# A change to a kernel

A Trainium2 kernel in raw Bass. Each change is traced through the code before it is run; then its result is given, and at the end why.

## The inputs

The reference program's inputs, by name, type and shape:

~~~text
dense_ctx: float32 [1024, 16]
ids: int32 [1024, 32]
tbl_0: float32 [1000, 16]
tbl_1: float32 [1250, 16]
tbl_2: float32 [1000, 16]
tbl_3: float32 [125000, 16]
tbl_4: float32 [1250, 16]
tbl_5: float32 [125000, 16]
tbl_6: float32 [1000, 16]
tbl_7: float32 [1250, 16]
tbl_8: float32 [1250, 16]
tbl_9: float32 [125000, 16]
tbl_10: float32 [12500, 16]
tbl_11: float32 [12500, 16]
tbl_12: float32 [125000, 16]
tbl_13: float32 [1250, 16]
tbl_14: float32 [125000, 16]
tbl_15: float32 [125000, 16]
tbl_16: float32 [12500, 16]
tbl_17: float32 [1250, 16]
tbl_18: float32 [1000, 16]
tbl_19: float32 [12500, 16]
tbl_20: float32 [12500, 16]
tbl_21: float32 [1250, 16]
tbl_22: float32 [1000, 16]
tbl_23: float32 [1250, 16]
tbl_24: float32 [1000, 16]
tbl_25: float32 [1250, 16]
tbl_26: float32 [1000, 16]
tbl_27: float32 [1250, 16]
tbl_28: float32 [12500, 16]
tbl_29: float32 [1250, 16]
tbl_30: float32 [1000, 16]
tbl_31: float32 [1250, 16]
W_top1: float32 [208, 512]
b_top1: float32 [512]
W_top2: float32 [512, 256]
b_top2: float32 [256]
W_top3: float32 [256, 1]
L0_rec_W0: float32 [32, 32, 64]
L0_rec_W1: float32 [32, 64, 64]
L0_rec_W2: float32 [32, 64, 64]
~~~

## The kernel

This version passes the check below. Lines that stand in the diff are not repeated here, as marked.

~~~python
from contextlib import ExitStack
import numpy as np
# ... lines 3 to 9 stand in the diff
AX_X = mybir.AxisListType.X
B, M, D = 1024, 32, 16
H = 64
P = 128
NT = B // P
SIDES, BLOCKS, ROWS = 2, 2, 32
COLS = ROWS * D
WIDE = BLOCKS * COLS
TILES = M * H // P
TILES0 = 16 * M // P
F1, F2 = 512, 256
NCTX = 16
# ... lines 22 to 87 stand in the diff
            return stack.enter_context(nc.sbuf_tensor(name, shape, dt))
# ... lines 89 to 95 stand in the diff
        wt2_sb = sb("wt2_sb", [P, F1 // P, F2])
        wt3_sb = sb("wt3_sb", [P, F2 // P])
# ... lines 98 to 120 stand in the diff
        w1_twice = sem("w1_twice")
        w2_twice = sem("w2_twice")
        w0_in = sem("w0_in")
        w1_in = sem("w1_in")
        w2_in = sem("w2_in")
        top_in = sem("top_in")
        w0_ready = sem("w0_ready")
# ... lines 128 to 146 stand in the diff
        unit_taken = sem("unit_taken")
        y_out = sem("y_out")
        x0_rows = nc.dram_tensor("x0_rows", (X_ROWS, PITCH), F32)
        w0a_twice = nc.dram_tensor("w0a_twice", (P // M, 2, M * TILES0 * H), F32).ap()
        w0b_twice = nc.dram_tensor("w0b_twice", (P // M, 2, M * TILES0 * H), F32).ap()
# ... lines 152 to 157 stand in the diff
            sp.dma_start(idx[:, 1:NT, :], ids[P:B, :].rearrange("(t p) m -> p t m", p=P)).then_inc(idx_in, 16)
            for twice, src in ((w0a_twice, w0a), (w0b_twice, w0b)):
                for n in range(2):
                    sp.dma_start(twice[:, n, :], src.rearrange("(q r) t k -> q (r t k)", q=P // M)
                                 ).then_inc(w0_twice, 16)
            for long, src, done in ((w1_long, w1, w1_twice), (w2_long, w2, w2_twice)):
                for n in range(2):
                    sp.dma_start(long.ap()[:, n, :], src.rearrange("p t k -> p (t k)")).then_inc(done, 16)
            sp.wait_ge(w0b_cleared, 1)
            sp.wait_ge(w0_twice, 64)
            here_by = [0 * ROTATIONS[V], 0 * ROTATIONS[W], ROTATIONS[V], 0 * ROTATIONS[X]]
            there_by = [ROTATIONS[V], ROTATIONS[W], ROTATIONS[W], ROTATIONS[X]]
            for t in range(TILES0):
                for q in range(P // M):
                    shift = int(there_by[t][q] - here_by[t][q])
                    r = (shift - 1) // 2
                    first = 0 if shift % 2 == 0 else 1
                    start = int(first - here_by[t][q]) % M
                    for dst, twice in ((w0_sb, w0a_twice), (w0b_sb, w0b_twice)):
                        if shift == M // 2 and dst is w0b_sb:
                            continue
# ... lines 179 to 194 stand in the diff
            load_w(w2_sb, w2_long, w2_in)
            sp.dma_start(wt1_sb[:, 0, :], wt1[0:P, :]).then_inc(top_in, 16)
            sp.dma_start(wt1_sb[0:K3, 1, :], wt1[P:P + K3, :]).then_inc(top_in, 16)
            sp.dma_start(wt2_sb[:], wt2.rearrange("(t p) n -> p t n", p=P)).then_inc(top_in, 16)
# ... lines 199 to 227 stand in the diff
                if g == 0:
# ... lines 229 to 270 stand in the diff
            for g, group in enumerate(FIRST_GROUPS):
# ... lines 272 to 399 stand in the diff
                for m in range(F1 // P):
                    op = act.activation(h1[:, m, :], top[:, m * P:(m + 1) * P], ACT.Relu,
                                        bias=bt1_sb[:, m:m + 1])
                op.then_inc(unit_taken, 1)
            def take_h2(i):
                act.wait_ge(unit_ready, 3 * i + 2)
                for m in range(F2 // P):
                    op = act.activation(h2[:, m, :], top[:, m * P:(m + 1) * P], ACT.Relu,
                                        bias=bt2_sb[:, m:m + 1])
                op.then_inc(unit_taken, 1)
            def take_y(i):
                act.wait_ge(unit_ready, 3 * i + 3)
# ... lines 412 to 444 stand in the diff
        @block.vector
        def _(dve):
            dve.memset(w0b_sb, 0.0).then_inc(w0b_cleared, 1)
# ... lines 448 to 493 stand in the diff
    from concourse.bass_utils import run_bass_kernel_spmd
    f = {k: np.asarray(v) for k, v in inputs.items()}
    row = np.arange(M)
    pick = np.zeros((M, TILES + 1 + len(ROTATIONS), P), np.float32)
    for p in range(P):
        for t in range(TILES):
            pick[2 * t + p // H, t, p] = 1
        pick[p % M, TILES, p] = 1
        for r in range(len(ROTATIONS)):
            pick[(p + ROTATIONS[r, p // M]) % M, TILES + 1 + r, p] = 1
    sel = np.concatenate([pick] * PARTS).astype(ml_dtypes.bfloat16)
    here_by = np.stack([0 * ROTATIONS[V], 0 * ROTATIONS[W], ROTATIONS[V], 0 * ROTATIONS[X]])
    there_by = ROTATIONS[[V, W, W, X]]
    assert sorted((there_by - here_by).ravel()) == list(range(1, 17)) and (there_by - here_by)[-1, -1] == 16
    here = (row + here_by[:, :, None]) % M
    there = (row + there_by[:, :, None]) % M
    w0 = f["L0_rec_W0"]
    as_w0 = lambda w: np.ascontiguousarray(w.reshape(TILES0, P, H).transpose(1, 0, 2))
    as_w = lambda w: np.ascontiguousarray(w.reshape(TILES, P, H).transpose(1, 0, 2))
    arrays = {
        "ids": f["ids"],
        "ctx_t": np.ascontiguousarray(f["dense_ctx"].T),
        **{f"tbl_{m}": f[f"tbl_{m}"] for m in range(M)},
        "sel": sel,
        "ident": np.eye(P, dtype=ml_dtypes.bfloat16),
        "w0a": as_w0(w0[here, there]),
        "w0b": as_w0(w0[there, here]),
        "w0d": np.ascontiguousarray(w0[row, row]),
        "w1": as_w(f["L0_rec_W1"]),
        "w2": as_w(f["L0_rec_W2"]),
        "wt1": f["W_top1"],
        "bt1": np.ascontiguousarray(f["b_top1"].reshape(F1 // P, P).T),
        "wt2": f["W_top2"],
        "bt2": np.ascontiguousarray(f["b_top2"].reshape(F2 // P, P).T),
        "wt3": np.ascontiguousarray(f["W_top3"].reshape(F2 // P, P).T),
    }
    nc = bacc.Bacc("TRN2", target_bir_lowering=False, num_devices=1)
    ap = {n: nc.dram_tensor(n, a.shape, mybir.dt.from_np(a.dtype), kind="ExternalInput").ap()
          for n, a in arrays.items()}
    out = nc.dram_tensor("y", (NT, P), F32, kind="ExternalOutput").ap()
    build(nc, ap["ids"], ap["ctx_t"], [ap[f"tbl_{m}"] for m in range(M)], ap["sel"], ap["ident"], ap["w0a"],
          ap["w0b"], ap["w0d"], ap["w1"], ap["w2"], ap["wt1"], ap["bt1"], ap["wt2"], ap["bt2"], ap["wt3"], out)
    r = run_bass_kernel_spmd(nc, [arrays], core_ids=[0])
    return r.results[0]["y"].reshape(B, 1)
~~~

## The check

Each version is built for the chip and then run in the instruction-level simulator with its race detector on. The run must end, and the outputs must be finite and agree with the reference within bounds. A version can fail by a data race, a semaphore race, a deadlock, NaN or inf, wrong values, a read of memory that it has not written, or a refusal by the build. The simulator fills memory that was never written with NaN and refuses most reads of bytes that still belong to an earlier tile.

## Change 1, to the kernel above

~~~diff
--- before.py
+++ after.py
@@ -3,7 +3,6 @@
 import concourse.bass as bass
 from concourse import mybir
 F32 = mybir.dt.float32
-BF16 = mybir.dt.bfloat16
 I32 = mybir.dt.int32
 ALU = mybir.AluOpType
 ACT = mybir.ActivationFunctionType
@@ -22,66 +21,77 @@
 PARTS = 3
 K3 = H + NCTX
 A, Bs = 0, 1
-HALF = TILES // 2
+QUADS, Q = 4, 32
+SLOTS = M // QUADS
+TURNS = 2
 V, W, X = range(3)
 ROTATIONS = np.array([[1, 2, 3, 4], [6, 9, 11, 14], [12, 13, 15, 16]])
 GROUPS = 16
 PER_GROUP = P // GROUPS
-X_ROWS = M + 2 * HALF
+X_ROWS = M + M // 2
 PITCH = B * D + 1088
 E_SHIFT = (2, 3)
-PHASES = [(0, A), (0, Bs), (1, A), (1, Bs), (2, A), (2, Bs)]
-MIX = {
-    0: [("dve", 0, 8), ("dve", 1, 9), ("dve", 2, 10), ("dve", 3, 11), ("dve", 4, 12), ("dve", 5, 13),
-        ("dve", 6, 14), ("dve", 7, 15)],
-    3: [("dve", 0, 8), ("dve", 1, 9), ("pool", 6), ("dve", 2, 10), ("dve", 3, 11), ("pool", 14),
-        ("dve", 4, 12), ("dve", 5, 13), ("pool", 7), ("dve", 15)],
-    5: [("dve", 0, 8), ("pool", 5), ("dve", 1, 9), ("pool", 13), ("dve", 2, 10), ("pool", 6),
-        ("dve", 3, 11), ("pool", 14), ("dve", 4, 12), ("pool", 7), ("dve", 15)],
-}
+LAYER0 = ((0, 0, 0), (3, 0, 1), (2, 1, 2), (1, 1, 1))
+X0_GROUPS = 3
+PHASES = [(0, 0, A), (0, 0, Bs), (0, 1, A), (0, 1, Bs)]
+for _i in range(NT):
+    PHASES += [(_i, 2, A)] + ([(_i + 1, 0, A)] if _i + 1 < NT else [])
+    PHASES += [(_i, 2, Bs)]
+    if _i + 1 < NT:
+        PHASES += [(_i + 1, 0, Bs), (_i + 1, 1, A), (_i + 1, 1, Bs)]
+NUMBER = {ph: n for n, ph in enumerate(PHASES)}
 def pool_share(i, layer, side):
     if layer == 0 or (i == 0 and layer == 1):
         return 0
-    return 5 if i == NT - 1 or (i == NT - 2 and layer == 2) else 3
-def products(i, layer, side):
+    return 5 if i == NT - 1 else 3
+POOL_AT = {0: (), 3: (4, 8, 11), 5: (2, 4, 6, 8, 10)}
+def tile_of(turn, slot):
+    return turn * SLOTS + slot % 2 * (SLOTS // 2) + slot // 2
+def steps_of(i, layer, side):
     if layer == 0:
-        return [("dve", 0, 8), ("dve", 1, 8)]
-    return MIX[pool_share(i, layer, side)]
-def slot_order(i, layer, side):
-    return [s for who, *slots in products(i, layer, side) for s in slots]
-def steps_before(i, layer, side):
-    per = {0: TILES0, 1: TILES, 2: TILES}
-    done = [per[l] for l, s in PHASES]
-    return i * sum(done) + sum(done[:PHASES.index((layer, side))])
-def step_of(i, layer, side, slot):
-    return steps_before(i, layer, side) + slot_order(i, layer, side).index(slot) + 1
-def all_products(who):
-    return [(i, layer, side, slots) for i in range(NT) for layer, side in PHASES
-            for w, *slots in products(i, layer, side) if w == who]
-DVE_PRODUCTS = all_products("dve")
-POOL_PRODUCTS = all_products("pool")
-RING, POOL_RING = 5, 2
-def ring_slots(n):
-    first = sum(len(slots) for _, _, _, slots in DVE_PRODUCTS[:n])
-    return sorted((first + h) % RING for h in range(len(DVE_PRODUCTS[n][3])))
-def last_step(n):
-    i, layer, side, slots = DVE_PRODUCTS[n]
-    if layer == 0:
-        return steps_before(i, layer, side) + 2 * products(i, layer, side).index(("dve", *slots)) + 2
-    return step_of(i, layer, side, slots[-1])
-def ring_free_after(n):
-    mine = ring_slots(n)
-    earlier = [k for k in range(max(0, n - RING), n) if set(ring_slots(k)) & set(mine)]
-    return last_step(earlier[-1]) if earlier else None
+        return [("dve", tile, bank, sb) for tile, bank, sb in LAYER0]
+    share = pool_share(i, layer, side)
+    dve = [("dve", tile_of(turn, s), turn, s) for turn in range(TURNS)
+           for s in range(SLOTS - share if turn == 0 else SLOTS)]
+    pool = [("pool", tile_of(0, s), 0, s) for s in range(SLOTS - share, SLOTS)]
+    out = []
+    for k, step in enumerate(dve):
+        while pool and POOL_AT[share][share - len(pool)] == k:
+            out.append(pool.pop(0))
+        out.append(step)
+    return out
+STEPS = [steps_of(*ph) for ph in PHASES]
+STEP_ENDS = np.cumsum([len(s) for s in STEPS]).tolist()
+DVE_STEPS = [(n, k) for n, s in enumerate(STEPS) for k, step in enumerate(s) if step[0] == "dve"]
+POOL_STEPS = [(n, k) for n, s in enumerate(STEPS) for k, step in enumerate(s) if step[0] == "pool"]
+DVE_COUNT = {nk: c + 1 for c, nk in enumerate(DVE_STEPS)}
+POOL_COUNT = {nk: c + 1 for c, nk in enumerate(POOL_STEPS)}
+def step_count(n, k):
+    return STEP_ENDS[n] - len(STEPS[n]) + k + 1
+def last_use(n, bank):
+    return max(DVE_COUNT[n, k] for k, step in enumerate(STEPS[n]) if step[0] == "dve" and step[2] == bank)
+def slot_users(i, side, slot, who, count):
+    return max([count[n, k] for layer in (1, 2) for n in [NUMBER[i, layer, side]]
+                for k, step in enumerate(STEPS[n]) if step[0] == who and step[3] == slot], default=0)
+ENDS_DVE = {n: max(DVE_COUNT[n, k] for k, s in enumerate(STEPS[n]) if s[0] == "dve") for n in range(len(PHASES))}
+RING, POOL_RING, ACCS, OUTS = 5, 2, 3, 2
 EARLY = 16
-SUM_AFTER = {(0, Bs, 1): (2, Bs), (1, A, 1): (0, A), (1, A, 5): (0, Bs), (1, Bs, 5): (1, A), (2, A, 5): (1, Bs),
-             (2, Bs, 5): (2, A)}
-INPUTS_AT = {(0, A): [(2, Bs)], (1, A): [(0, A), (0, Bs)], (1, Bs): [(1, A)], (2, A): [(1, Bs)], (2, Bs): [(2, A)]}
-H2_AT, Y_AT = 8, 12
+SUM_AFTER = {(2, Bs, 8): [(0, 2, A)], (2, Bs, 10): [(1, 0, A)], (1, A, 8): [(-1, 2, Bs)], (1, A, 10): [(0, 0, Bs)],
+             (1, Bs, 9): [(0, 1, A)], (2, A, 9): [(0, 1, Bs)]}
+SUM_AFTER_FIRST = {(1, A, 8): [(0, 0, A)], (1, A, 10): [(0, 0, Bs)]}
+SUM_ROWS = [(layer, side) for layer in range(3) for side in range(SIDES)]
+def sums_after(i, layer, side, k):
+    table = SUM_AFTER_FIRST if i == 0 and (layer, side) == (1, A) else SUM_AFTER
+    phases = [(i + j, l, s) for j, l, s in table.get((layer, side, k), [])]
+    return [ph for ph in phases if ph in NUMBER]
+SUMMED = []
+for _n, _ph in enumerate(PHASES):
+    for _k in range(sum(s[0] == "dve" for s in STEPS[_n])):
+        SUMMED += sums_after(*_ph, _k)
+SUMMED += [ph for ph in PHASES if ph not in SUMMED]
+H1_AT, H2_AT, Y_AT = (1, Bs, 12), (2, A, 6), (2, A, 13)
 FIRST_GROUPS = (range(0, 16), range(16, 28), range(28, 32))
-N_TOP_LOADS = 10
-def outputs_before(i, layer, side):
-    return i * len(PHASES) + PHASES.index((layer, side))
+N_TOP_LOADS = 9
 def build(nc, ids, ctx_t, tables, sel, ident, w0a, w0b, w0d, w1, w2, wt1, bt1, wt2, bt2, wt3, out):
     with ExitStack() as stack:
         def sb(name, shape, dt=F32):
@@ -89,7 +99,7 @@
         def sem(name):
             return stack.enter_context(nc.semaphore(name))
         w0_sb = sb("w0_sb", [P, TILES0, H])
-        w0d_sb = sb("w0d_sb", [P, H])
+        w0d_sb = sb("w0d_sb", [SIDES * M, H])
         w1_sb = sb("w1_sb", [P, TILES, H])
         w2_sb = sb("w2_sb", [P, TILES, H])
         wt1_sb = sb("wt1_sb", [P, 2, F1])
@@ -98,23 +108,23 @@
         bt1_sb = sb("bt1_sb", [P, F1 // P])
         bt2_sb = sb("bt2_sb", [P, F2 // P])
         idx = sb("idx", [P, NT, M], I32)
-        emb = sb("emb", [P, M, D])
-        x0rep = sb("x0rep", [P, SIDES, TILES, WIDE])
-        shifted = sb("shifted", [P, SIDES, 2, WIDE])
-        squares = sb("squares", [SIDES * BLOCKS * M, COLS])
+        emb = sb("emb", [P, 2, M, D])
+        x0rep = sb("x0rep", [P, X0_GROUPS, SLOTS, WIDE])
+        lay = sb("lay", [P, SIDES, len(E_SHIFT), WIDE])
+        squares = sb("squares", [SIDES * M, WIDE])
         xk_copy = sb("xk_copy", [P, SIDES, WIDE])
         z = sb("z", [P, RING, WIDE])
         z_pool = sb("z_pool", [P, POOL_RING, WIDE])
-        row_sums = sb("row_sums", [P, len(PHASES), ROWS])
+        layer_out = sb("layer_out", [P, OUTS, COLS])
+        row_sums = sb("row_sums", [P, 2, len(SUM_ROWS), ROWS])
         in12 = sb("in12", [P, P])
         in3 = sb("in3", [K3, P])
         h1 = sb("h1", [P, F1 // P, P])
         h2 = sb("h2", [P, F2 // P, P])
         y_sb = sb("y_sb", [1, P])
         w0b_sb = z[:, 0, 0:TILES0 * H].rearrange("p (t k) -> p t k", t=TILES0)
-        xk = stack.enter_context(nc.psum_tensor("xk", [P, SIDES, WIDE], F32))
-        acc = stack.enter_context(nc.psum_tensor("acc", [P, SIDES, COLS], F32))
-        layer_out = stack.enter_context(nc.psum_tensor("layer_out", [P, COLS], F32))
+        xk = stack.enter_context(nc.psum_tensor("xk", [P, TURNS, WIDE], F32))
+        acc = stack.enter_context(nc.psum_tensor("acc", [P, ACCS, COLS], F32))
         top = stack.enter_context(nc.psum_tensor("top", [P, COLS], F32))
         w0b_cleared = sem("w0b_cleared")
         w0_twice = sem("w0_twice")
@@ -128,19 +138,20 @@
         idx_first_in = sem("idx_first_in")
         idx_in = sem("idx_in")
         gathered_first = [sem(f"gathered_first{g}") for g in range(len(FIRST_GROUPS))]
-        gathered = sem("gathered")
+        gathered = [sem(f"gathered{e}") for e in range(2)]
         saved_first = [sem(f"saved_first{g}") for g in range(len(FIRST_GROUPS))]
-        x0_saved = sem("x0_saved")
+        x0_saved = [sem(f"x0_saved{e}") for e in range(2)]
         ctx_in = sem("ctx_in")
-        shifted_in = [sem(f"shifted_in{side}") for side in range(SIDES)]
-        x0_loaded = [[sem(f"x0_loaded{side}_{t}") for t in range(TILES)] for side in range(SIDES)]
+        lay_in = [[sem(f"lay_in{side}_{n}") for n in range(len(E_SHIFT))] for side in range(SIDES)]
+        rows_in = [sem(f"rows_in{side}") for side in range(SIDES)]
+        x0_in = [[sem(f"x0_in{g}_{s}") for s in range(SLOTS)] for g in range(X0_GROUPS)]
         squares_ready = sem("squares_ready")
+        xk_copied = sem("xk_copied")
+        xk_ready = [sem(f"xk_ready{turn}") for turn in range(TURNS)]
         z_ready = sem("z_ready")
         z_pool_ready = sem("z_pool_ready")
         step_done = sem("step_done")
-        xk_ready = sem("xk_ready")
-        xk_copied = sem("xk_copied")
-        layer_out_ready = sem("layer_out_ready")
+        acc_taken = sem("acc_taken")
         reduced = sem("reduced")
         inputs_in = sem("inputs_in")
         unit_ready = sem("unit_ready")
@@ -152,6 +163,8 @@
         w1_long = nc.dram_tensor("w1_long", (P, 2, TILES * H), F32)
         w2_long = nc.dram_tensor("w2_long", (P, 2, TILES * H), F32)
         block = stack.enter_context(nc.Block())
+        def copied_before(n):
+            return sum(PHASES[m][1] < 2 for m in range(n + 1))
         @block.sync
         def _(sp):
             sp.dma_start(idx[:, 0, :], ids[0:P, :]).then_inc(idx_first_in, 16)
@@ -179,16 +192,19 @@
                         rows = twice[q].rearrange("n (r t k) -> (n r) t k", r=M, t=TILES0)[start:start + M, t, :]
                         tiles = dst[r::PER_GROUP, 0:TILES0:TILES0 - 1, :] if shift % 2 == 0 else dst[r::PER_GROUP, 1:3, :]
                         sp.dma_start(tiles, rows.rearrange("(g e) k -> g e k", e=2)).then_inc(w0_in, 16)
-            for q in range(P // M):
-                sp.dma_start(w0d_sb[q * M:(q + 1) * M, :], w0d).then_inc(top_in, 16)
+            for side in range(SIDES):
+                sp.dma_start(w0d_sb[side * M:(side + 1) * M, :], w0d).then_inc(top_in, 16)
             def load_w(dst, long, done):
-                for j in range(2):
-                    for odd in range(2):
-                        src = bass.AP(long, odd * H * 2 * TILES * H + j * HALF * H,
-                                      [[PER_GROUP * 2 * TILES * H + H, HALF], [2 * TILES * H, PER_GROUP],
-                                       [1, HALF * H]])
-                        sp.dma_start(dst[j * H:(j + 1) * H, odd * HALF:(odd + 1) * HALF, :].rearrange(
-                            "p t k -> p (t k)"), src).then_inc(done, 16)
+                half = SLOTS // 2
+                for turn in range(TURNS):
+                    for q in range(QUADS):
+                        for odd in range(2):
+                            src = bass.AP(long, (odd * H + (q + turn) % 2 * Q) * 2 * TILES * H + 4 * q * H,
+                                          [[PER_GROUP * 2 * TILES * H + H, Q // PER_GROUP], [2 * TILES * H, PER_GROUP],
+                                           [1, half * H]])
+                            at = turn * SLOTS + odd * half
+                            sp.dma_start(dst[q * Q:(q + 1) * Q, at:at + half, :].rearrange("p t k -> p (t k)"), src
+                                         ).then_inc(done, 16)
             sp.wait_ge(w1_twice, 32)
             load_w(w1_sb, w1_long, w1_in)
             sp.wait_ge(w2_twice, 32)
@@ -199,29 +215,40 @@
             sp.dma_start(wt3_sb[:], wt3).then_inc(top_in, 16)
             sp.dma_start(bt1_sb[:], bt1).then_inc(top_in, 16)
             sp.dma_start(bt2_sb[:], bt2).then_inc(top_in, 16)
-            def load_ctx(i):
-                sp.dma_start(in3[H:K3, :], ctx_t[:, i * P:(i + 1) * P]).then_inc(ctx_in, 16)
-            load_ctx(0)
+            sp.dma_start(in3[H:K3, :], ctx_t[:, 0:P]).then_inc(ctx_in, 16)
             def save_x0(i, lo, hi, row, done):
                 dst = bass.AP(x0_rows, row * PITCH + i * P * D, [[D, P], [PITCH, hi - lo], [1, D]])
-                sp.dma_start(dst, emb[:, lo:hi, :]).then_inc(done, 16)
+                sp.dma_start(dst, emb[:, i % 2, lo:hi, :]).then_inc(done, 16)
             def columns(i, side):
                 return (i * SIDES + side) * WIDE
-            def load_shifted(i, side):
-                for n, shift in enumerate(E_SHIFT):
-                    src = bass.AP(x0_rows, shift * PITCH + columns(i, side),
-                                  [[2 * PITCH, GROUPS], [2 * PITCH, PER_GROUP], [1, WIDE]])
-                    sp.dma_start(shifted[:, side, n, :], src).then_inc(shifted_in[side], 16)
-                for c in range(BLOCKS):
-                    at = (side * BLOCKS + c) * M
-                    sp.dma_start(squares[at:at + M, :],
-                                 bass.AP(x0_rows, columns(i, side) + c * COLS, [[PITCH, M], [1, COLS]])
-                                 ).then_inc(shifted_in[side], 16)
+            def load_lay(i, side, n):
+                src = bass.AP(x0_rows, E_SHIFT[n] * PITCH + columns(i, side),
+                              [[2 * PITCH, GROUPS], [2 * PITCH, PER_GROUP], [1, WIDE]])
+                sp.dma_start(lay[:, side, n, :], src).then_inc(lay_in[side][n], 16)
+            def load_rows(i, side):
+                sp.dma_start(squares[side * M:(side + 1) * M, :],
+                             bass.AP(x0_rows, columns(i, side), [[PITCH, M], [1, WIDE]])).then_inc(rows_in[side], 16)
             def load_x0(i, side, slot):
-                row = 2 * (slot % HALF) + slot // HALF
-                src = bass.AP(x0_rows, row * PITCH + columns(i, side),
+                g = (i * SIDES + side) % X0_GROUPS
+                src = bass.AP(x0_rows, slot * PITCH + columns(i, side),
                               [[2 * PITCH, GROUPS], [0, PER_GROUP], [1, WIDE]])
-                sp.dma_start(x0rep[:, side, slot, :], src).then_inc(x0_loaded[side][slot], 16)
+                sp.dma_start(x0rep[:, g, slot, :], src).then_inc(x0_in[g][slot], 16)
+            def load_side(i, side):
+                if i > 0:
+                    sp.wait_ge(step_done, STEP_ENDS[NUMBER[i - 1, 0, side]])
+                load_lay(i, side, 0)
+                for slot in range(SLOTS):
+                    bi, bs = divmod(i * SIDES + side - X0_GROUPS, SIDES)
+                    if bi >= 0:
+                        sp.wait_ge(z_ready, slot_users(bi, bs, slot, "dve", DVE_COUNT))
+                        used = slot_users(bi, bs, slot, "pool", POOL_COUNT)
+                        if used:
+                            sp.wait_ge(z_pool_ready, used)
+                    load_x0(i, side, slot)
+                    if slot == 1:
+                        load_lay(i, side, 1)
+                    if slot == 2:
+                        load_rows(i, side)
             for g, group in enumerate(FIRST_GROUPS):
                 sp.wait_ge(gathered_first[g], 16 * len(group))
                 save_x0(0, group[0], group[-1] + 1, group[0], saved_first[g])
@@ -229,42 +256,32 @@
                     save_x0(0, 0, X_ROWS - M, M, saved_first[g])
             for g in range(len(FIRST_GROUPS)):
                 sp.wait_ge(saved_first[g], 32 if g == 0 else 16)
-            order = slot_order(0, 1, A)
             for side in range(SIDES):
-                load_shifted(0, side)
-                for slot in order[0:3]:
-                    load_x0(0, side, slot)
-            for side in range(SIDES):
-                for slot in order[3:]:
-                    load_x0(0, side, slot)
+                load_side(0, side)
             for i in range(1, NT):
-                sp.wait_ge(gathered, 16 * M * i)
-                save_x0(i, 0, M, 0, x0_saved)
-                save_x0(i, 0, X_ROWS - M, M, x0_saved)
-                sp.wait_ge(x0_saved, 32 * i)
-                for side in range(SIDES):
-                    sp.wait_ge(step_done, steps_before(i - 1, 0, side) + TILES0)
-                    load_shifted(i, side)
-                for side in range(SIDES):
-                    for slot in slot_order(i - 1, 2, side):
-                        sp.wait_ge(step_done, step_of(i - 1, 2, side, slot))
-                        load_x0(i, side, slot)
-                    if side == A and i > 1:
-                        sp.wait_ge(unit_ready, 3 * (i - 2) + 1)
-                        load_ctx(i - 1)
-                        sp.wait_ge(unit_taken, 3 * (i - 2) + 3)
-                        sp.dma_start(out[i - 2:i - 1, :], y_sb[:]).then_inc(y_out, 16)
-            sp.wait_ge(unit_ready, 3 * (NT - 2) + 1)
-            load_ctx(NT - 1)
-            for i in (NT - 2, NT - 1):
-                sp.wait_ge(unit_taken, 3 * i + 3)
-                sp.dma_start(out[i:i + 1, :], y_sb[:]).then_inc(y_out, 16)
+                turn = (i + 1) // 2
+                sp.wait_ge(gathered[i % 2], 16 * M * turn)
+                save_x0(i, 0, M, 0, x0_saved[i % 2])
+                save_x0(i, 0, X_ROWS - M, M, x0_saved[i % 2])
+                sp.wait_ge(x0_saved[i % 2], 32 * turn)
+                load_side(i, A)
+                if i > 1:
+                    sp.wait_ge(unit_taken, 3 * (i - 2) + 3)
+                    sp.dma_start(in3[H:K3, :], ctx_t[:, (i - 1) * P:i * P]).then_inc(ctx_in, 16)
+                    sp.dma_start(out[i - 2:i - 1, :], y_sb[:]).then_inc(y_out, 16)
+                load_side(i, Bs)
+            i = NT
+            sp.wait_ge(unit_taken, 3 * (i - 2) + 3)
+            sp.dma_start(in3[H:K3, :], ctx_t[:, (i - 1) * P:i * P]).then_inc(ctx_in, 16)
+            sp.dma_start(out[i - 2:i - 1, :], y_sb[:]).then_inc(y_out, 16)
+            sp.wait_ge(unit_taken, 3 * (NT - 1) + 3)
+            sp.dma_start(out[NT - 1:NT, :], y_sb[:]).then_inc(y_out, 16)
             sp.wait_ge(y_out, 16 * NT)
         @block.gpsimd
         def _(pool):
             def gather(i, m, landed):
                 pool.indirect_dma_start(
-                    out=emb[:, m, :], out_offset=None, in_=tables[m],
+                    out=emb[:, i % 2, m, :], out_offset=None, in_=tables[m],
                     in_offset=bass.IndirectOffsetOnAxis(ap=idx[:, i, m:m + 1], axis=0),
                 ).then_inc(landed, 16)
             pool.wait_ge(idx_first_in, 16)
@@ -272,128 +289,158 @@
                 for m in group:
                     gather(0, m, gathered_first[g])
             pool.wait_ge(idx_in, 16)
-            for g, group in enumerate(FIRST_GROUPS):
-                pool.wait_ge(saved_first[g], 32 if g == 0 else 16)
-                for m in group:
-                    gather(1, m, gathered)
-            n = 0
-            for i in range(NT):
-                mine = [p for p in POOL_PRODUCTS if p[0] == i]
-                second = [(i + 1, m) for m in range(EARLY, M)] if 1 <= i < NT - 1 else []
-                first = [(i + 2, m) for m in range(EARLY)] if i < NT - 2 else []
-                of_layer = {layer: [p for p in mine if p[1] == layer] for layer in (1, 2)}
-                for layer, gathers in ((1, second), (2, first)):
-                    turns = of_layer[layer]
-                    done = 0
-                    for k, (_, _, side, (slot,)) in enumerate(turns):
-                        more = -(-len(gathers) * (k + 1) // len(turns))
-                        for j, m in gathers[done:more]:
-                            if m == 0:
-                                pool.wait_ge(x0_saved, 32 * (j - 1))
-                            gather(j, m, gathered)
-                        done = more
-                        pool.wait_ge(x0_loaded[side][slot], 16 * i + 16)
-                        pool.wait_ge(xk_copied, i * 4 + PHASES.index((layer, side)) - 1)
-                        if n >= POOL_RING:
-                            bi, bl, bs, (bslot,) = POOL_PRODUCTS[n - POOL_RING]
-                            pool.wait_ge(step_done, step_of(bi, bl, bs, bslot))
-                        pool.tensor_mul(z_pool[:, n % POOL_RING, :], x0rep[:, side, slot, :],
-                                        xk_copy[:, side, :]).then_inc(z_pool_ready, 1)
-                        n += 1
+            for m in range(M):
+                gather(1, m, gathered[1])
+            def gather_later(j, m):
+                if m == 0:
+                    if j == 2:
+                        for g in range(len(FIRST_GROUPS)):
+                            pool.wait_ge(saved_first[g], 32 if g == 0 else 16)
+                    else:
+                        pool.wait_ge(x0_saved[j % 2], 32 * ((j - 1) // 2))
+                gather(j, m, gathered[j % 2])
+            for n, (i, layer, side) in enumerate(PHASES):
+                if layer == 0:
+                    continue
+                if layer == 1:
+                    later = [(i + 1, m) for m in range(EARLY, M)] if 1 <= i < NT - 1 else []
+                else:
+                    later = [(i + 2, m) for m in range(EARLY)] if i < NT - 2 else []
+                later = later[side * len(later) // 2:(side + 1) * len(later) // 2]
+                mine = [k for k, step in enumerate(STEPS[n]) if step[0] == "pool"]
+                done = 0
+                for c, k in enumerate(mine):
+                    more = -(-len(later) * (c + 1) // len(mine))
+                    for j, m in later[done:more]:
+                        gather_later(j, m)
+                    done = more
+                    slot = STEPS[n][k][3]
+                    g = i * SIDES + side
+                    pool.wait_ge(x0_in[g % X0_GROUPS][slot], 16 * (g // X0_GROUPS + 1))
+                    pool.wait_ge(xk_copied, copied_before(NUMBER[i, layer - 1, side]))
+                    count = POOL_COUNT[n, k]
+                    if count > POOL_RING:
+                        pool.wait_ge(step_done, step_count(*POOL_STEPS[count - 1 - POOL_RING]))
+                    pool.tensor_mul(z_pool[:, (count - 1) % POOL_RING, :], x0rep[:, g % X0_GROUPS, slot, :],
+                                    xk_copy[:, side, :]).then_inc(z_pool_ready, 1)
         @block.tensor
         def _(pe):
             def keep_busy(count):
                 for _ in range(count):
-                    pe.matmul(acc[0:H, A, :], w1_sb[:, 0, :], w1_sb[:, 0:COLS // H, :].rearrange("p t k -> p (t k)"),
+                    pe.matmul(acc[0:H, 0, :], w1_sb[:, 0, :], w1_sb[:, 0:COLS // H, :].rearrange("p t k -> p (t k)"),
                               start=True, stop=True)
             def make_h1(i):
+                pe.wait_ge(inputs_in, i + 1)
                 pe.wait_ge(ctx_in, 16 * (i + 1))
                 for m in range(F1 // P):
                     o = top[:, m * P:(m + 1) * P]
                     pe.matmul(o, wt1_sb[:, 0, m * P:(m + 1) * P], in12[:], start=True, stop=False)
                     last = pe.matmul(o, wt1_sb[0:K3, 1, m * P:(m + 1) * P], in3[:], start=False, stop=True)
                 last.then_inc(unit_ready, 1)
-            def make_h2():
+            def make_h2(i):
+                pe.wait_ge(unit_taken, 3 * i + 1)
                 for m in range(F2 // P):
                     for k in range(F1 // P):
                         last = pe.matmul(top[:, m * P:(m + 1) * P], wt2_sb[:, k, m * P:(m + 1) * P],
                                          h1[:, k, :], start=(k == 0), stop=(k == F1 // P - 1))
                 last.then_inc(unit_ready, 1)
-            def make_y():
+            def make_y(i):
+                pe.wait_ge(unit_taken, 3 * i + 2)
                 for k in range(F2 // P):
                     last = pe.matmul(top[0:1, 0:P], wt3_sb[:, k:k + 1], h2[:, k, :],
                                      start=(k == 0), stop=(k == F2 // P - 1))
                 last.then_inc(unit_ready, 1)
-            pe.wait_ge(w1_in, 64)
+            pe.wait_ge(w1_in, 256)
             pe.wait_ge(gathered_first[-1], 16 * len(FIRST_GROUPS[-1]))
             keep_busy(4)
             pe.wait_ge(saved_first[-1], 16)
             keep_busy(2)
             pe.wait_ge(w0_ready, 1)
-            pe.wait_ge(top_in, 16 * N_TOP_LOADS)
-            pe.wait_ge(w2_in, 64)
-            dve_n = pool_n = 0
-            for i in range(NT):
-                for layer, side in PHASES:
-                    w = {0: w0_sb, 1: w1_sb, 2: w2_sb}[layer]
-                    if i > 0 or layer > 0:
-                        before = PHASES[PHASES.index((layer, side)) - SIDES]
-                        pe.wait_ge(layer_out_ready, outputs_before(i if layer else i - 1, *before) + 1)
-                    if layer == 0:
-                        pe.wait_ge(squares_ready, i + 1)
+            pe.wait_ge(top_in, 16 * (N_TOP_LOADS - 1))
+            pe.wait_ge(w2_in, 256)
+            for n, (i, layer, side) in enumerate(PHASES):
+                w = {0: w0_sb, 1: w1_sb, 2: w2_sb}[layer]
+                bank = acc[:, n % ACCS, :]
+                if n >= ACCS:
+                    pe.wait_ge(acc_taken, n - ACCS + 1)
+                for k, (who, tile, _, _) in enumerate(STEPS[n]):
+                    if i > 0 and (layer, side, k) == H1_AT:
+                        make_h1(i - 1)
+                    if i > 0 and (layer, side, k) == H2_AT:
+                        make_h2(i - 1)
+                    if i > 0 and (layer, side, k) == Y_AT:
+                        make_y(i - 1)
+                    if who == "pool":
+                        src = z_pool[:, (POOL_COUNT[n, k] - 1) % POOL_RING, :]
+                        pe.wait_ge(z_pool_ready, POOL_COUNT[n, k])
+                    else:
+                        src = z[:, (DVE_COUNT[n, k] - 1) % RING, :]
+                        pe.wait_ge(z_ready, DVE_COUNT[n, k])
+                    last = k == len(STEPS[n]) - 1
+                    if layer == 0 and last:
+                        pe.wait_ge(squares_ready, i * SIDES + side + 1)
                         for c in range(BLOCKS):
-                            at = (side * BLOCKS + c) * M
-                            pe.matmul(acc[c * H:(c + 1) * H, side, :], w0d_sb[at:at + M, :], squares[at:at + M, :],
-                                      start=True, stop=False)
-                    step, last_step = 0, (TILES if layer else TILES0) - 1
-                    for who, *slots in products(i, layer, side):
-                        for h, slot in enumerate(slots):
-                            if (layer, side) == (1, A) and i > 0:
-                                if step == H2_AT:
-                                    pe.wait_ge(unit_taken, 3 * (i - 1) + 1)
-                                    make_h2()
-                                if step == Y_AT:
-                                    pe.wait_ge(unit_taken, 3 * (i - 1) + 2)
-                                    make_y()
-                            if who == "pool":
-                                src = z_pool[:, pool_n % POOL_RING, :]
-                                pool_n += 1
-                                pe.wait_ge(z_pool_ready, pool_n)
-                            else:
-                                src = z[:, ring_slots(dve_n)[h], :]
-                                if h == 0:
-                                    pe.wait_ge(z_ready, dve_n + 1)
-                            tile = slot if layer else step
-                            for c in range(BLOCKS):
-                                mm = pe.matmul(acc[c * H:(c + 1) * H, side, :], w[:, tile, :],
-                                               src[:, c * COLS:(c + 1) * COLS],
-                                               start=(layer > 0 and step == 0), stop=(step == last_step))
-                            mm.then_inc(step_done, 1)
-                            step += 1
-                        if who == "dve":
-                            dve_n += 1
-                    if (layer, side) == (0, Bs) and i > 0:
-                        pe.wait_ge(inputs_in, i * len(INPUTS_AT))
-                        make_h1(i - 1)
-            pe.wait_ge(inputs_in, NT * len(INPUTS_AT))
+                            pe.matmul(bank[c * H:(c + 1) * H, :], w0d_sb[side * M:(side + 1) * M, :],
+                                      squares[side * M:(side + 1) * M, c * COLS:(c + 1) * COLS],
+                                      start=False, stop=False)
+                    for c in range(BLOCKS):
+                        mm = pe.matmul(bank[c * H:(c + 1) * H, :], w[:, tile, :], src[:, c * COLS:(c + 1) * COLS],
+                                       start=(k == 0), stop=last)
+                    mm.then_inc(step_done, 1)
             make_h1(NT - 1)
-            pe.wait_ge(unit_taken, 3 * (NT - 1) + 1)
-            make_h2()
-            pe.wait_ge(unit_taken, 3 * (NT - 1) + 2)
-            make_y()
+            make_h2(NT - 1)
+            make_y(NT - 1)
         @block.scalar
         def _(act):
-            def square(i):
-                for side in range(SIDES):
-                    act.wait_ge(shifted_in[side], 64 * (i + 1))
-                act.activation(squares[:], squares[:], ACT.Square).then_inc(squares_ready, 1)
-            def inputs(i, phases):
-                for layer, side in phases:
+            def fill_first(n):
+                i, layer, side = PHASES[n]
+                if n:
+                    act.wait_ge(z_ready, last_use(n - 1, 0))
+                if layer == 0:
+                    act.wait_ge(lay_in[side][0], 16 * (i + 1))
+                    src = lay[:, side, 0, :]
+                else:
+                    act.wait_ge(xk_copied, copied_before(NUMBER[i, layer - 1, side]))
+                    src = xk_copy[:, side, :]
+                act.activation(xk[:, 0, :], src, ACT.Copy).then_inc(xk_ready[0], 1)
+            def fill_second(n):
+                i, layer, side = PHASES[n]
+                if n:
+                    act.wait_ge(z_ready, last_use(n - 1, 1))
+                if layer == 0:
+                    act.wait_ge(lay_in[side][1], 16 * (i + 1))
+                    act.activation(xk[:, 1, :], lay[:, side, 1, :], ACT.Copy).then_inc(xk_ready[1], 1)
+                    act.wait_ge(rows_in[side], 16 * (i + 1))
+                    of_side = squares[side * M:(side + 1) * M, :]
+                    act.activation(of_side, of_side, ACT.Square).then_inc(squares_ready, 1)
+                else:
+                    for q in range(QUADS):
+                        other = q ^ 1
+                        op = act.activation(xk[q * Q:(q + 1) * Q, 1, :],
+                                            xk_copy[other * Q:(other + 1) * Q, side, :], ACT.Copy)
+                    op.then_inc(xk_ready[1], 1)
+            def evacuate(n):
+                i, layer, side = PHASES[n]
+                bank = acc[:, n % ACCS, :]
+                act.wait_ge(step_done, STEP_ENDS[n])
+                if layer < 2:
+                    for c in range(BLOCKS):
+                        for half in range(2):
+                            op = act.activation(xk_copy[half * H:(half + 1) * H, side, c * COLS:(c + 1) * COLS],
+                                                bank[c * H:(c + 1) * H, :], ACT.Relu)
+                    op.then_inc(xk_copied, 1)
+                if n >= OUTS:
+                    act.wait_ge(reduced, SUMMED.index(PHASES[n - OUTS]) + 1)
+                act.activation(layer_out[:, n % OUTS, :], bank, ACT.Relu).then_inc(acc_taken, 1)
+            def inputs(i):
+                act.wait_ge(reduced, SUMMED.index((i, 2, Bs)) + 1)
+                if i > 0:
+                    act.wait_ge(unit_ready, 3 * (i - 1) + 1)
+                for row, (layer, side) in enumerate(SUM_ROWS):
                     dst = in12[layer * H:(layer + 1) * H, :] if layer < 2 else in3[0:H, :]
                     for c in range(BLOCKS):
                         at = (side * BLOCKS + c) * ROWS
-                        op = act.activation(dst[:, at:at + ROWS],
-                                            row_sums[c * H:(c + 1) * H, PHASES.index((layer, side)), :], ACT.Copy)
+                        op = act.activation(dst[:, at:at + ROWS], row_sums[c * H:(c + 1) * H, i % 2, row, :], ACT.Copy)
                 op.then_inc(inputs_in, 1)
             def take_h1(i):
                 act.wait_ge(unit_ready, 3 * i + 1)
@@ -412,33 +459,37 @@
                 if i > 0:
                     act.wait_ge(y_out, 16 * i)
                 act.activation(y_sb[:], top[0:1, 0:P], ACT.Copy).then_inc(unit_taken, 1)
-            square(0)
-            act.wait_ge(top_in, 16 * N_TOP_LOADS)
-            for i in range(NT):
-                for layer, side in PHASES:
-                    act.wait_ge(step_done, steps_before(i, layer, side) + (TILES if layer else TILES0))
-                    if layer < 2:
-                        for into, landed in ((xk, xk_ready), (xk_copy, xk_copied)):
-                            for c in range(BLOCKS):
-                                for half in range(2):
-                                    op = act.activation(
-                                        into[half * H:(half + 1) * H, side, c * COLS:(c + 1) * COLS],
-                                        acc[c * H:(c + 1) * H, side, :], ACT.Relu)
-                            op.then_inc(landed, 1)
-                    before = outputs_before(i, layer, side)
-                    if before:
-                        act.wait_ge(reduced, before)
-                    act.activation(layer_out[:], acc[:, side, :], ACT.Relu).then_inc(layer_out_ready, 1)
-                    if (layer, side) in INPUTS_AT and not (i == 0 and layer == 0):
-                        inputs(i if layer else i - 1, INPUTS_AT[layer, side])
-                    if (layer, side) == (0, Bs) and i > 0:
-                        take_h1(i - 1)
-                        take_h2(i - 1)
-                        take_y(i - 1)
-                    if (layer, side) == (2, A) and i < NT - 1:
-                        square(i + 1)
-            act.wait_ge(reduced, NT * len(PHASES))
-            inputs(NT - 1, INPUTS_AT[0, A])
+            taken = 0
+            for n, (i, layer, side) in enumerate(PHASES):
+                short = n > 0 and PHASES[n - 1][1] == 0
+                before = n - 1 if not short else 0
+                if layer:
+                    before = max(before, NUMBER[i, layer - 1, side] + 1)
+                while taken < before:
+                    evacuate(taken)
+                    taken += 1
+                fill_first(n)
+                if i > 0 and (layer, side) == (2, A):
+                    inputs(i - 1)
+                if n == 0:
+                    act.wait_ge(top_in, 16 * (N_TOP_LOADS - 1))
+                if (layer, side) == (0, A) and i > 1:
+                    take_h2(i - 2)
+                fill_second(n)
+                if short:
+                    while taken < n:
+                        evacuate(taken)
+                        taken += 1
+                if (layer, side) == (2, A) and i > 0:
+                    take_h1(i - 1)
+                if (layer, side) == (0, A) and i > 1:
+                    take_y(i - 2)
+            while taken < len(PHASES):
+                evacuate(taken)
+                taken += 1
+            take_h2(NT - 2)
+            take_y(NT - 2)
+            inputs(NT - 1)
             take_h1(NT - 1)
             take_h2(NT - 1)
             take_y(NT - 1)
@@ -448,46 +499,34 @@
             dve.wait_ge(w0_in, 16 * 31)
             dve.tensor_add(w0_sb[:], w0_sb[:], w0b_sb).then_inc(w0_ready, 1)
             dve.wait_ge(w0_ready, 1)
-            def sum_over_d(i, phase):
-                dve.wait_ge(layer_out_ready, outputs_before(i, *phase) + 1)
-                dve.tensor_reduce(row_sums[:, PHASES.index(phase), :],
-                                  layer_out[:].rearrange("p (b d) -> p b d", d=D), AX_X, ALU.add
+            def sum_over_d(phase):
+                i, layer, side = phase
+                n = NUMBER[phase]
+                dve.wait_ge(acc_taken, n + 1)
+                dve.tensor_reduce(row_sums[:, i % 2, SUM_ROWS.index((layer, side)), :],
+                                  layer_out[:, n % OUTS, :].rearrange("p (b d) -> p b d", d=D), AX_X, ALU.add
                                   ).then_inc(reduced, 1)
-            n = 0
-            for i in range(NT):
-                for layer, side in PHASES:
-                    mine = [slots for who, *slots in products(i, layer, side) if who == "dve"]
-                    for k, slots in enumerate(mine):
-                        if ring_free_after(n) is not None:
-                            dve.wait_ge(step_done, ring_free_after(n))
-                        for slot in slots:
-                            dve.wait_ge(x0_loaded[side][slot], 16 * i + 16)
-                        if len(slots) == 2:
-                            by = slots[1] - slots[0]
-                            other = x0rep[:, side, slots[0]:slots[1] + 1:by, :]
-                            lo, hi = ring_slots(n)
-                            dst = z[:, lo:hi + 1:hi - lo, :]
-                        else:
-                            other = x0rep[:, side, slots[0], :]
-                            dst = z[:, ring_slots(n)[0], :]
-                        if layer == 0:
-                            dve.wait_ge(shifted_in[side], 64 * (i + 1))
-                            one = shifted[:, side, k, :]
-                        else:
-                            if k == 0:
-                                dve.wait_ge(xk_ready, i * 4 + PHASES.index((layer, side)) - 1)
-                            one = xk[:, side, :]
-                        if len(slots) == 2:
-                            one = one.unsqueeze(1).to_broadcast([P, 2, WIDE])
-                        dve.tensor_mul(dst, one, other).then_inc(z_ready, 1)
-                        n += 1
-                        if (layer, side, k) in SUM_AFTER:
-                            phase = SUM_AFTER[layer, side, k]
-                            if phase != (2, Bs):
-                                sum_over_d(i, phase)
-                            elif i > 0:
-                                sum_over_d(i - 1, phase)
-            sum_over_d(NT - 1, (2, Bs))
+            done = 0
+            for n, (i, layer, side) in enumerate(PHASES):
+                g = i * SIDES + side
+                filled = [False, False]
+                mine = [(k, step) for k, step in enumerate(STEPS[n]) if step[0] == "dve"]
+                for c, (k, (_, _, bank, other)) in enumerate(mine):
+                    count = DVE_COUNT[n, k]
+                    if count > RING:
+                        dve.wait_ge(step_done, step_count(*DVE_STEPS[count - 1 - RING]))
+                    if not filled[bank]:
+                        dve.wait_ge(xk_ready[bank], n + 1)
+                        filled[bank] = True
+                    if layer < 2:
+                        dve.wait_ge(x0_in[g % X0_GROUPS][other], 16 * (g // X0_GROUPS + 1))
+                    src = x0rep[:, g % X0_GROUPS, other, :]
+                    dve.tensor_mul(z[:, (count - 1) % RING, :], xk[:, bank, :], src).then_inc(z_ready, 1)
+                    for phase in sums_after(i, layer, side, c):
+                        sum_over_d(phase)
+                        done += 1
+            for phase in SUMMED[done:]:
+                sum_over_d(phase)
 def kernel(**inputs):
     import ml_dtypes
     import concourse.bacc as bacc
~~~

### Trace

1. The diff, hunk by hunk.
 - Constants: `TILES`=16 stays, and `SLOTS`=8, `TURNS`=2, `QUADS`=4 arrive. `PHASES` is interleaved across batch tiles. `LAYER0`, `POOL_AT`, `SUM_AFTER`, `H1_AT`, `H2_AT` and `Y_AT` are new tables.
 - Buffers: `w0d_sb`, `emb` (2 deep), `x0rep` (3 groups of 8), `lay`, `squares`, `layer_out` (now SBUF) and `row_sums`. PSUM holds `xk` 4 banks, `acc` 3, `top` 1.
 - Semaphores: pairs of `gathered` and `x0_saved`, plus `lay_in`, `rows_in`, `x0_in`, `xk_ready[2]`, `acc_taken`.
 - Sync queue: `load_w`, `load_side`, context and output DMAs. GpSimd: gathers and products.
 - TensorE: a flat loop over `PHASES` with the top units inserted at steps. ScalarE: `fill_first`, `fill_second`, `evacuate`, and moved `inputs`/`take_*`. VectorE: single products and sums.

2. Space and legality. PSUM is 4+3+1 = 8 banks, all of it. `x0rep` falls from 128 to 96 KiB per partition. `emb` grows by 2 KiB and `layer_out` adds 4, so SBUF shrinks. Each VectorE product has one PSUM input (`xk[:, bank, :]`) and one SBUF input; the Trainium skill's PSUM page allows at most one tensor input from PSUM. GpSimd reads `x0rep` and `xk_copy`, both in SBUF. This closes.

3. Load counts. `load_w` issues 2·4·2 = 16 DMAs, and 16·16 = 256 matches `pe.wait_ge(w1_in, 256)`. `top_in` gets 2 (`w0d`) + 2 (`wt1`) + `wt2`, `wt3`, `bt1`, `bt2` = 8, and `N_TOP_LOADS - 1` is 8. Both close.

4. Do the layer 0 tiles meet their weights? The unchanged lines put odd shifts in tiles 1:3 and even shifts in tiles 0 and 3. For shift 2r+2, `first`=0, so partition (g, r) of tile 3 holds the pair (2g+1, 2g+3+2r). For shift 2r+1, `first`=1, so tile 1 holds (2g+1, 2g+2+2r).
   In the new code bank 0 holds `E_SHIFT[0]`=2, which is row 2+2g+2e, and slot 1 holds row 2g+1. So `(3, 0, 1)` multiplies the pair (2g+1, 2g+2+2e), which belongs to tile 1. `(1, 1, 1)` gives (2g+1, 2g+3+2e), which belongs to tile 3. The old code used tile = step with `("dve", 0, 8), ("dve", 1, 8)`, so tile 1 had shift 2 and tile 3 shift 3. Tiles 1 and 3 are swapped: finite but wrong values, if the run gets to an end.

5. Are gathers and x0 reloads ordered? `gather(1, ...)` goes to the second `emb` half. Gathers for j=2 wait on all of `saved_first`, and j=4 waits `x0_saved[0] >= 32`, which is batch 2 saved. Reload of group 0 at (1, Bs) waits for users of (0, A) through `slot_users`; turn 1 always uses all 8 slots on VectorE, so the count covers layer 2. Pool users are waited on separately. VectorE skips `x0_in` in layer 2, but layer 1 of the same side waited on all eight slots. This closes.

6. Are `xk`, `acc` and `layer_out` reused safely? `fill_first(n)` waits for `last_use(n - 1, 0)`, and `fill_second(n)` for bank index 1, each covering two separate PSUM banks. TensorE waits `acc_taken >= n - 2` before reusing `acc` bank n % 3. `evacuate` overwrites `xk_copy[side]` only after `STEP_ENDS[n]`, when earlier Pool products have been consumed. `layer_out` is guarded by `reduced` for phase n-2. `row_sums[i % 2]` is next written after an `acc_taken` that follows `inputs(i-2)` on ScalarE, a strict FIFO. No unordered access shows.

7. Do the inserted top units progress in a middle trip, i=3? The phase order is (3,1,A), (3,1,Bs), (3,2,A), (4,0,A), (3,2,Bs).
   TensorE at (3,1,Bs) step 12 waits `inputs_in >= 3`. ScalarE issues `inputs(2)` at (3,2,A), after evacuating through (3,1,A) and after `fill_first`, which needs only bank index 0 of (3,1,Bs); share 3 ends that at step 5. Good.
   At (3,2,A) step 6, `make_h2(2)` needs `take_h1(2)`, which ScalarE issues after `fill_second` of that phase. At step 13, `make_y(2)` waits `unit_taken >= 8`, which is `take_h2(2)`. ScalarE issues that in phase (4,0,A), after `fill_first` there, whose VectorE condition is bank index 0 of (3,2,A), ending at step 5. So the middle trip runs.

8. The same question for the last trip, i=7. `PHASES` ends (7,1,A), (7,1,Bs), (7,2,A), (7,2,Bs); no (8,0,A) exists. TensorE at (7,2,A) step 13 runs `make_y(6)`: `pe.wait_ge(unit_taken, 3 * i + 2)`, that is 20. Increments up to `take_h1(6)` give 19. The twentieth is `take_h2(6)`.
   In the ScalarE loop `take_h2(i - 2)` runs only at `(0, A)`, whose largest i is 7, giving `take_h2(5)`. `take_h2(6)` is the line `take_h2(NT - 2)` after the loop, behind `while taken < len(PHASES): evacuate(taken)`.

9. Is (7,2,A) evacuated behind that wait? At n=(7,2,Bs), the preceding phase has layer 2, so `short` is false and `before = n - 1`; evacuation stops at (7,1,Bs). The two fills pass: share 5 gives 11 VectorE products, and TensorE has done steps 0 to 12, enough to free the ring for the last one.
   Then the `while` calls `evacuate` on (7,2,A), with `act.wait_ge(step_done, STEP_ENDS[n])`. That end needs steps 13 to 15, which TensorE has queued behind the wait for 20. ScalarE waits for TensorE and TensorE for ScalarE. No other line increments `unit_taken`, so the cycle holds on every schedule.

10. Remaining places: the sync queue's wait `unit_taken >= 3 * (NT - 2) + 3` also never passes, as a consequence. `SUM_AFTER` indices reach 10, and share 5 has 11 products, so none is lost.

11. Weighing. The swapped tiles of step 4 would fail the comparison, but outputs are compared only after the run ends. The cycle at (7,2,A) step 13 is certain and stops the run first. The forecast is a deadlock in the last batch tile.

Verdict before the run: it deadlocks (chance of passing: 2 in 100).

### Result

The version deadlocked.

~~~text
DeadlockException: Deadlock detected!
simulate(): machine quiescent with 38 timeline(s) still parked — deadlock:
  Core 0: PE waits for ACT, ACT waits for PE.
  Core 0: PE is stuck at I-3632 (Matmult, kernel.py:350): unit_taken (Sem163) is 19 and must be >= 20. ACT I-4538 (Activation, kernel.py:454) would add 1, but comes 5 instructions after I-4531, where ACT is stuck; 4 more instructions would add to it.
  Core 0: A
~~~

## Trying a fix

Steps 8 and 9 found it: PE at I-3632 is `make_y(6)`, with `unit_taken` at 19 of 20; ACT's I-4538 is in `take_h2(NT - 2)`, behind stuck I-4531, the (7,2,A) evacuation. The message is cut afterwards. Step 4's swapped `LAYER0` tiles are mended too.

~~~diff
--- before.py
+++ after.py
@@ -32,5 +32,5 @@
 PITCH = B * D + 1088
 E_SHIFT = (2, 3)
-LAYER0 = ((0, 0, 0), (3, 0, 1), (2, 1, 2), (1, 1, 1))
+LAYER0 = ((0, 0, 0), (1, 0, 1), (2, 1, 2), (3, 1, 1))
 X0_GROUPS = 3
 PHASES = [(0, 0, A), (0, 0, Bs), (0, 1, A), (0, 1, Bs)]
@@ -485,9 +485,9 @@
                 if (layer, side) == (0, A) and i > 1:
                     take_y(i - 2)
+            take_h2(NT - 2)
+            take_y(NT - 2)
             while taken < len(PHASES):
                 evacuate(taken)
                 taken += 1
-            take_h2(NT - 2)
-            take_y(NT - 2)
             inputs(NT - 1)
             take_h1(NT - 1)
~~~

After both fills of (7,2,Bs), `take_h2(6)` needs only `make_h2(6)` at step 6, already passed. It supplies 20, `make_y(6)` runs, and `take_y(6)` supplies 21 before the last evacuations. No count changes. The tile swap leaves banks and slots alone, and pairs each product with the weights loaded for it. The remaining risk is a race in the tail that the deadlock hid, or another wrong mapping; both look unlikely from the code. Chance of passing: 88 in 100.

The patched version passed the check.

The run confirms that the cycle is gone and that the last batch tile ends with values in bounds; the patched version was not run on a chip. The patch cures the fault. On ScalarE the evacuation of (7,2,A) now also stands behind `take_y(6)`. A place right after `fill_first` at (7,2,Bs) would do as well for `take_h2(6)`. The `LAYER0` hunk was not tested alone.

## Why change 1 failed

The rule comes from the code: an engine cannot pass a wait while an increment that it still needs stands behind a wait that only its own later instructions can meet. Before the change, `take_h1`, `take_h2` and `take_y` for `i - 1` stood at (0, Bs) and the matching TensorE calls no later than (1, A), all phases of the same tile i, which the last tile also has.

The Trainium skill's hang page lists unsatisfiable semaphore waits as a hang cause, and its tensor engine page calls ScalarE's queue strict FIFO, so a chip would hang too (not run).

The trace in hindsight. The forecast was right. Steps 8 and 9 decided it.

Step 9 is false in "No other line increments `unit_taken`". `take_h1` and `take_y` increment it too, and the message counts "4 more instructions" after I-4538: `take_y(6)`, then `take_h1(7)`, `take_h2(7)` and `take_y(7)`. All stand later on ScalarE, so the cycle holds. Step 1 also calls `SUM_AFTER`, `H2_AT` and `Y_AT` new, but the removed lines already define them; the change rewrites their contents, and nothing in the forecast rests on it.

Step 4's second fault was masked by the deadlock. The patched version does not have it: its tuple pairs tile 1 with bank index 0 and tile 3 with bank index 1. The failing run settles nothing about those values, and no run had the swapped tiles without the deadlock.

To carry over. When consumer calls are hung on a phase of the next batch tile in an interleaved schedule, trace the last tile, where that phase is missing, and check what the moved call now stands behind on its engine.
